# Ordering of the ACT and DVE reads of the query projection in the attention phase of a cross-attention plus soft-MoE kernel

A Trainium2 kernel in raw Bass, reviewed for correctness before it was run.

## The reference

~~~python
import numpy as np
import jax
import jax.numpy as jnp
def _softmax(x, axis=-1):
    return jax.nn.softmax(x, axis=axis)
def _gelu(x):
    return jax.nn.gelu(x, approximate=True)
def _silu(x):
    return jax.nn.silu(x)
def _sigmoid(x):
    return jax.nn.sigmoid(x)
def _layernorm(x, axis=-1, eps=1e-05):
    m = jnp.mean(x, axis=axis, keepdims=True)
    v = jnp.var(x, axis=axis, keepdims=True)
    return (x - m) / jnp.sqrt(v + eps)
def _scatter_add(tgt, idx, src, axis=0):
    return tgt.at[idx].add(src)
def _segment_sum(src, seg, n):
    return jax.ops.segment_sum(src, seg, n)
kernel_name = 'mk_xattn_ffn_d1_seqx_r4_dd884b'
def setup_inputs(seed: int=0):
    np.random.seed(seed)
    _w = jnp.asarray
    def _rec_inputs():
        import jax
        import jax.numpy as jnp
        _rk = jax.random.key(seed)
        x = 7.22e-05 + 1 * jax.random.normal(jax.random.fold_in(_rk, 1), (16, 100, 256), jnp.float32)
        _lenS = 100 - jax.random.randint(jax.random.fold_in(_rk, 7), (16,), 0, max(1, 100 // 4) + 1, jnp.int32)
        _lenS2 = 361 - jax.random.randint(jax.random.fold_in(_rk, 8), (16,), 0, max(1, 361 // 4) + 1, jnp.int32)
        _ctx_1024P = jax.random.normal(jax.random.fold_in(_rk, 11), (16, 16, 256), jnp.float32)
        _ctx_1024c = jax.random.dirichlet(jax.random.fold_in(_rk, 511), 0.3 * jnp.ones((16,), jnp.float32), (16, 361))
        _ctx_1024t = jnp.einsum('bsk,bkd->bsd', _ctx_1024c, _ctx_1024P)
        _ctx_1024t = _ctx_1024t * jax.lax.rsqrt(jnp.mean(jnp.square(_ctx_1024t)) + 1e-12) * 0.953939
        ctx_1024 = 4.13588e-05 + 0.999923 * (_ctx_1024t + 0.3 * jax.random.normal(jax.random.fold_in(_rk, 611), (16, 361, 256), jnp.float32))
        _validS = jnp.arange(100)[None, :] < _lenS[:, None]
        _validS2 = jnp.arange(361)[None, :] < _lenS2[:, None]
        _causal = jnp.tril(jnp.ones((100, 100), dtype=bool))
        mask_Bx1x1xS2_ff1 = jnp.where(jnp.ones((16, 1, 1, 361), dtype=bool), 1.0, 0.0).astype(jnp.float32)
        return (x, ctx_1024, mask_Bx1x1xS2_ff1)
    x, ctx_1024, mask_Bx1x1xS2_ff1 = _rec_inputs()
    def _L0_xattn_setup():
        import jax, jax.numpy as jnp
        import numpy as np
        B, S, D, H = (4, 512, 256, 16)
        HD = D // H
        key = jax.random.key(seed)
        ks = jax.random.split(key, 11)
        scale = 1.0 / np.sqrt(D)
        inp = {'query': jax.random.normal(ks[0], (B, S, D), jnp.float32), 'key': jax.random.normal(ks[1], (B, S, D), jnp.float32), 'value': jax.random.normal(ks[2], (B, S, D), jnp.float32), 'mask': jnp.ones((B, 1, 1, S), jnp.float32), 'wq': jax.random.normal(ks[3], (D, D), jnp.float32) * scale, 'bq': jnp.zeros((D,), jnp.float32), 'wk': jax.random.normal(ks[4], (D, D), jnp.float32) * scale, 'bk': jnp.zeros((D,), jnp.float32), 'wv': jax.random.normal(ks[5], (D, D), jnp.float32) * scale, 'bv': jnp.zeros((D,), jnp.float32), 'wo': jax.random.normal(ks[6], (D, D), jnp.float32) * scale, 'bo': jnp.zeros((D,), jnp.float32)}
        return inp
    _L0_xattn_all = _L0_xattn_setup()
    _L0_xattn_in = {k: v for k, v in _L0_xattn_all.items() if k in ('wq', 'bq', 'wk', 'bk', 'wv', 'bv', 'wo', 'bo')}
    del _L0_xattn_all
    def _L0_ffn_setup():
        import jax, jax.numpy as jnp
        import numpy as np
        B, N, D = (4, 1024, 256)
        E, S, F = (16, 64, 512)
        DO = 256
        EPS = 1e-05
        def _layernorm(x, g, b):
            mu = jnp.mean(x, axis=-1, keepdims=True)
            var = jnp.mean(jnp.square(x - mu), axis=-1, keepdims=True)
            return (x - mu) * jax.lax.rsqrt(var + EPS) * g + b
        key = jax.random.key(seed)
        ks = jax.random.split(key, 8)
        d = {'x': jax.random.normal(ks[0], (B, N, D), dtype=jnp.float32), 'norm_g': jnp.ones((D,), jnp.float32), 'norm_b': jnp.zeros((D,), jnp.float32), 'slot_g': jnp.ones((D,), jnp.float32), 'slot_b': jnp.zeros((D,), jnp.float32), 'scale': jnp.ones((1,), jnp.float32), 'slot_embeds': jax.random.normal(ks[1], (E, S, D), jnp.float32) / np.sqrt(D), 'Wg': jax.random.normal(ks[2], (E, D, F), jnp.float32) * np.sqrt(2.0 / (D + F)), 'bg': jnp.zeros((E, F), jnp.float32), 'Wu': jax.random.normal(ks[3], (E, D, F), jnp.float32) * np.sqrt(2.0 / (D + F)), 'bu': jnp.zeros((E, F), jnp.float32), 'Wd': jax.random.normal(ks[4], (E, F, DO), jnp.float32) * np.sqrt(2.0 / (F + DO)), 'bd': jnp.zeros((E, DO), jnp.float32)}
        return d
    _L0_ffn_all = _L0_ffn_setup()
    _L0_ffn_in = {k: v for k, v in _L0_ffn_all.items() if k in ('norm_g', 'norm_b', 'slot_g', 'slot_b', 'scale', 'slot_embeds', 'Wg', 'bg', 'Wu', 'bu', 'Wd', 'bd')}
    del _L0_ffn_all
    return {'x': x, 'ctx_1024': ctx_1024, 'mask_Bx1x1xS2_ff1': mask_Bx1x1xS2_ff1, 'L0_xattn_wq': _L0_xattn_in['wq'], 'L0_xattn_bq': _L0_xattn_in['bq'], 'L0_xattn_wk': _L0_xattn_in['wk'], 'L0_xattn_bk': _L0_xattn_in['bk'], 'L0_xattn_wv': _L0_xattn_in['wv'], 'L0_xattn_bv': _L0_xattn_in['bv'], 'L0_xattn_wo': _L0_xattn_in['wo'], 'L0_xattn_bo': _L0_xattn_in['bo'], 'L0_ffn_norm_g': _L0_ffn_in['norm_g'], 'L0_ffn_norm_b': _L0_ffn_in['norm_b'], 'L0_ffn_slot_g': _L0_ffn_in['slot_g'], 'L0_ffn_slot_b': _L0_ffn_in['slot_b'], 'L0_ffn_scale': _L0_ffn_in['scale'], 'L0_ffn_slot_embeds': _L0_ffn_in['slot_embeds'], 'L0_ffn_Wg': _L0_ffn_in['Wg'], 'L0_ffn_bg': _L0_ffn_in['bg'], 'L0_ffn_Wu': _L0_ffn_in['Wu'], 'L0_ffn_bu': _L0_ffn_in['bu'], 'L0_ffn_Wd': _L0_ffn_in['Wd'], 'L0_ffn_bd': _L0_ffn_in['bd']}
def reference(x, ctx_1024, mask_Bx1x1xS2_ff1, L0_xattn_wq, L0_xattn_bq, L0_xattn_wk, L0_xattn_bk, L0_xattn_wv, L0_xattn_bv, L0_xattn_wo, L0_xattn_bo, L0_ffn_norm_g, L0_ffn_norm_b, L0_ffn_slot_g, L0_ffn_slot_b, L0_ffn_scale, L0_ffn_slot_embeds, L0_ffn_Wg, L0_ffn_bg, L0_ffn_Wu, L0_ffn_bu, L0_ffn_Wd, L0_ffn_bd):
    import jax
    import jax.numpy as jnp
    def _L0_xattn_ref(query, key, value, mask, wq, bq, wk, bk, wv, bv, wo, bo):
        import jax, jax.numpy as jnp
        import numpy as np
        B, S, D, H = (4, 512, 256, 16)
        HD = D // H
        b = query.shape[0]
        q = query @ wq + bq
        k = key @ wk + bk
        v = value @ wv + bv
        def split_heads(x):
            return x.reshape(b, -1, H, HD).transpose(0, 2, 1, 3)
        q, k, v = (split_heads(q), split_heads(k), split_heads(v))
        score = jnp.einsum('bhqd,bhkd->bhqk', q, k) / jnp.sqrt(jnp.float32(HD))
        score = score + (1.0 - mask) * -1000000000.0
        alpha = jax.nn.softmax(score, axis=-1)
        context = jnp.einsum('bhqk,bhkd->bhqd', alpha, v)
        context = context.transpose(0, 2, 1, 3).reshape(b, -1, D)
        return context @ wo + bo
    def _L0_ffn_ref(x, norm_g, norm_b, slot_g, slot_b, scale, slot_embeds, Wg, bg, Wu, bu, Wd, bd):
        import jax, jax.numpy as jnp
        import numpy as np
        B, N, D = (4, 1024, 256)
        E, S, F = (16, 64, 512)
        DO = 256
        EPS = 1e-05
        def _layernorm(x, g, b):
            mu = jnp.mean(x, axis=-1, keepdims=True)
            var = jnp.mean(jnp.square(x - mu), axis=-1, keepdims=True)
            return (x - mu) * jax.lax.rsqrt(var + EPS) * g + b
        x = _layernorm(x, norm_g, norm_b)
        se = _layernorm(slot_embeds, slot_g, slot_b) * scale
        logits = jnp.einsum('bnd,esd->bnes', x, se)
        dispatch = jax.nn.softmax(logits, axis=1)
        combine = jax.nn.softmax(logits.reshape(x.shape[0], x.shape[1], -1), axis=-1)
        slots = jnp.einsum('bnd,bnes->besd', x, dispatch)
        gate = jax.nn.gelu(jnp.einsum('besd,edf->besf', slots, Wg) + bg[None, :, None, :], approximate=False)
        up = jnp.einsum('besd,edf->besf', slots, Wu) + bu[None, :, None, :]
        eout = jnp.einsum('besf,efo->beso', gate * up, Wd) + bd[None, :, None, :]
        eout = eout.reshape(eout.shape[0], -1, eout.shape[-1])
        return jnp.einsum('bns,bso->bno', combine, eout)
    x = x + _L0_xattn_ref(_layernorm(x, axis=-1), ctx_1024, ctx_1024, mask_Bx1x1xS2_ff1, L0_xattn_wq, L0_xattn_bq, L0_xattn_wk, L0_xattn_bk, L0_xattn_wv, L0_xattn_bv, L0_xattn_wo, L0_xattn_bo)
    x = x + _L0_ffn_ref(_layernorm(x, axis=-1), L0_ffn_norm_g, L0_ffn_norm_b, L0_ffn_slot_g, L0_ffn_slot_b, L0_ffn_scale, L0_ffn_slot_embeds, L0_ffn_Wg, L0_ffn_bg, L0_ffn_Wu, L0_ffn_bu, L0_ffn_Wd, L0_ffn_bd)
    return x
_drawn_inputs = setup_inputs
def setup_inputs(seed=0):
    import zlib
    import numpy as np
    out = dict(_drawn_inputs(seed))
    spreads = {'L0_xattn_bq': (0.0, 0.1),
     'L0_xattn_bk': (0.0, 0.1),
     'L0_xattn_bv': (0.0, 0.1),
     'L0_xattn_bo': (0.0, 0.1),
     'L0_ffn_norm_g': (1.0, 0.2),
     'L0_ffn_norm_b': (0.0, 0.1),
     'L0_ffn_slot_g': (1.0, 0.2),
     'L0_ffn_slot_b': (0.0, 0.1),
     'L0_ffn_bg': (0.0, 0.1),
     'L0_ffn_bu': (0.0, 0.1),
     'L0_ffn_bd': (0.0, 0.1)}
    factors = {}
    for name, (base, spread) in spreads.items():
        noise = np.random.default_rng([zlib.crc32(name.encode()), seed]).standard_normal(out[name].shape)
        drawn = base * np.exp(spread * noise) if base else spread * noise
        out[name] = jnp.asarray(drawn.astype(out[name].dtype))
    for name, factor in factors.items():
        out[name] = (out[name] * factor).astype(out[name].dtype)
    return out
~~~

## The kernel before

This version failed with a data race:

~~~text
PsumBankConflict: PSUM bank conflict (core 0): DVE READ(at_proj0) and the earlier Activation READ(at_proj0) both use PSUM bank 0, partitions 0-31, and nothing orders them: the earlier instruction is Activation instruction #18 and engine DVE is only synchronized with Activation instructions through #17. Two engines may not access one 2048-byte PSUM bank within the same 32-partition quadrant at the same time, reads included and whether or not their bytes overlap (here partitions 0-127 on Activation and 0-127 on DVE): the bank is one single-ported RAM per partition and the hardware does not arbitrate. On trn2 the NEFF runs to completion and NRT reports TRAINIUM_NC_ERROR_TYPE_PSUM_COLLISION (NRT_EXEC_COMPLETED_WITH_ERR, code 1004), a colliding read can return corrupted data and a colliding Activation or DVE write is mostly dropped; measured for every pairing of a PE write, an Activation read or write and a DVE read or write in one block, clean across quadrants and across banks. Order the two with a semaphore wait, or put them on different banks. (neuron-cc's scheduler fences such pairs, in a pass concourse does not run; Tile serializes the accesses to each PSUM bank.)
Prior Instruction I-1717 : ACT Activation out=[dt.float32r@kq_n_set+1286:[[1848, 128], [1, 100]]] in=[dt.float32@at_proj0_set+300:[[512, 128], [1, 100]], dt.float32@bq_set+1:[[2, 128], [1, 1]], 1, 0] func=ActivationFunctionType.Identity  update:S[q_hi]++1
[cut]
~~~

Parts that the change does not touch are left out, as marked.

~~~python
from contextlib import ExitStack
import concourse.bass as bass
from concourse import mybir
ALU = mybir.AluOpType
ACT = mybir.ActivationFunctionType
AX = mybir.AxisListType
F32 = mybir.dt.float32
F32R = mybir.dt.float32r
BF16 = mybir.dt.bfloat16
F16 = mybir.dt.float16
P = 128
BANK = 512
B, N, S, D = 16, 100, 361, 256
H = 16
HD = D // H
SCALE_INV = HD ** 0.5
MASK_ADD = 1e9
LN_EPS = 1e-5
E, SL, F = 16, 64, 512
PRODUCTS = [(0, 0), (1, 0), (0, 1)]
KQ_LOADS = 4 * len(PRODUCTS) + 2
TILE = 64
ROW_MASK = HD * len(PRODUCTS)
ROW_MAX = ROW_MASK + 2
ROWS_A = ROW_MAX
ROWS_B = TILE + ROW_MAX + 2
SW = S + 1
KC, NKC = 121, 3
KLAST = S - KC * (NKC - 1)
HH = H // 2
NPAIR = H // 2
NHALF = 2 * NKC
NBUF = 3
SLOTS = 15
AT = {
# ... lines 36 to 39 left out
    "k": (4, 8), "k_hi": (6, 9), "k_lo": (6, 9), "ln": 3, "xl": 4, "xlT": 7, "xlT_out": 8,
    "q": 9, "q_hi": 10, "q_lo": 10,
}
OW = 3 * HD + 1
V_GROUPS = [(0, 2), (2, 3)]
# ... lines 45 to 58 left out
SC = E * SL // P
SG = SC // 2
BH = B // 2
ROWS = BH * SL
FC = F // P
# ... lines 64 to 67 left out
SLOTS_RT = 6
AT_RT = {
# ... lines 70 to 74 left out
def attention_phase(nc, ctx, a, keep):
# ... lines 76 to 78 left out
    def sb(name, shape, dt):
        return ctx.enter_context(nc.sbuf_tensor(name, shape, dt))
    def sem(name):
        return ctx.enter_context(nc.semaphore(name))
    def psum(name, shape):
        return ctx.enter_context(nc.psum_tensor(name, shape, F32))
# ... lines 85 to 126 left out
    kq_dram = [nc.dram_tensor(f"kq_parts{i}", [D, 2, SW + N], F32, kind="Internal").ap() for i in range(NBUF)]
    mask_dram = nc.dram_tensor("mask_parts", [B, 2, SW], F32, kind="Internal").ap()
# ... lines 129 to 136 left out
    xlT_done, xlT_ready, q_done, k_done, v_done = sem("xlT_done"), sem("xlT_ready"), sem("q_done"), sem("k_done"), sem("v_done")
    k_hi, k_lo, q_hi, q_lo = sem("k_hi"), sem("k_lo"), sem("q_hi"), sem("q_lo")
    parts_stored, kq_in = sem("parts_stored"), [sem(f"kq_in{i}") for i in range(NBUF)]
    v_hi, v_res, v_mid, v_lo = sem("v_hi"), sem("v_res"), sem("v_mid"), sem("v_lo")
# ... lines 141 to 181 left out
        load_ctx(1, 1, ctx_in[1])
        load_ctx(2, 2)
        load_w("o")
        sp.dma_start(x_all[:, 4:B], x[4:B].rearrange("b n d -> n b d")).then_inc(x_in[1], 16)
        sp.wait_ge(mask_done, 1)
        sp.dma_start(mask_dram, mask_p[:].bitcast(F32)).then_inc(mask_stored, 16)
        sp.wait_ge(one_set, 1)
        for i in range(NBUF):
            sp.wait_ge(qt_zero, i + 1)
            for c in range(2):
                row = TILE * c + ROW_MASK
                sp.dma_start(qt[i][row:row + 2, :, N * c:N * c + N].bitcast(F32), one_rows[:].bitcast(F32)).then_inc(qt_set, 16)
        sp.wait_ge(mask_stored, 16)
        def step(b, t, trip):
            out, weights, maxima, values, keys = stages(t)
            if maxima:
                m, i = b + 1, (t + 1) % NBUF
                sp.wait_ge(max_hi, m + 1)
                sp.wait_ge(max_lo, m + 1)
                for c in range(2):
                    for r in range(2):
                        row = TILE * c + ROW_MAX + r
                        sp.dma_start(qt[i][row:row + 1, :, N * c:N * c + N].bitcast(F32), max_p[NPAIR * c:NPAIR * c + NPAIR, r, :].bitcast(F32)).then_inc(maxrow_in, 16)
                if t + 4 < B:
                    sp.wait_ge(v_done, 2 * m + 2)
                    sp.sem_inc(waited, 1)
                    load_ctx(b + 4, (t + 4) % NBUF)
            if keys:
                p, i = b + 3, (t + 3) % NBUF
                sp.wait_ge(k_lo, 2 * p + 2)
                sp.wait_ge(q_lo, 2 * p + 2)
                sp.dma_start(kq_dram[i].rearrange("(c p) r k -> p c r k", p=P), kq_n[:].bitcast(F32)).then_inc(parts_stored, 16)
                if weights:
                    sp.wait_ge(st_done, NHALF * (b + 1))
                if t < 0:
                    sp.wait_ge(kt_set, p + 1)
                    sp.wait_ge(qt_set, 32 * NBUF)
                for c in range(2):
                    rows = slice(TILE * c + ROW_MASK, TILE * c + ROW_MAX)
                    sp.dma_start(kt[i][rows, :, :].bitcast(F32), at(mask_dram, p).rearrange("r (o k) -> r o k", o=1).broadcast_to([2, NPAIR, SW])
                                 ).then_inc(kq_in[i], 16)
                sp.wait_ge(parts_stored, 16 * p + 16)
                by_head = kq_dram[i].rearrange("(h d) r k -> d h r k", d=HD)
                for c in range(2):
                    hs = slice(NPAIR * c, NPAIR * c + NPAIR)
                    for n, (kp, qp) in enumerate(PRODUCTS):
                        rows = slice(TILE * c + HD * n, TILE * c + HD * n + HD)
                        sp.dma_start(kt[i][rows, :, :].bitcast(F32), by_head[:, hs, kp, 0:SW]).then_inc(kq_in[i], 16)
                        sp.dma_start(qt[i][rows, :, N * c:N * c + N].bitcast(F32), by_head[:, hs, qp, SW:SW + N]).then_inc(kq_in[i], 16)
        steps(sp, step)
    @block.gpsimd
    def _(pool):
        def residual(lo, hi):
            nc.gpsimd.tensor_tensor(x1_all[:, lo:hi], x_all[:, lo:hi], bo_v[:].rearrange("p (o d) -> p o d", o=1).broadcast_to([N, hi - lo, D]),
                                    ALU.add).then_inc(base_ready, 1)
        pool.memset(one_rows[:].bitcast(F32), 1.0).then_inc(one_set, 1)
        for i in range(NBUF):
            pool.memset(qt[i][:].bitcast(F32), 0.0).then_inc(qt_zero, 1)
        def step(b, t, trip):
            out, weights, maxima, values, keys = stages(t)
            p, n, m = b + 3, b + 2, b + 1
            if keys:
                pool.wait_ge(ln_mv, p + 1)
                if t >= -2:
                    pool.wait_ge(xl_ready, p)
                pool.sem_inc(waited, 1)
                nc.gpsimd.tensor_scalar(var_eps[:], mv[:, 1:2], LN_EPS, None, ALU.add).then_inc(ln_var, 1)
                pool.wait_ge(ln_var, p + 1)
                nc.gpsimd.tensor_tensor(rstd[:], var_eps[:], neg_half[0:N, :], ALU.pow).then_inc(ln_rstd, 1)
            def value_low(g):
                j0, j1 = V_GROUPS[g]
                kn = KC if j1 < NKC else KLAST
                pool.wait_ge(v_res, 2 * n + g + 1)
                pool.wait_ge(v_mid, 2 * n + g + 1)
                nc.gpsimd.tensor_tensor(v_part(v3[(t + 2) % NBUF], 2, j0, j1, kn), v_heads(v_r, j0, j1, kn),
                                        v_part(v3[(t + 2) % NBUF], 1, j0, j1, kn), ALU.subtract).then_inc(v_lo, 1)
            for i in range(NHALF):
                if weights and i in pool_halves:
                    low_part(nc.gpsimd, pool, b, t, i, p_lo_pool)
                if values and i < 2:
                    value_low(i)
            if t == -2:
                pool.wait_ge(slot_means, SC)
                nc.gpsimd.tensor_scalar(slot_ve[:], slot_mv[:, :, 1], LN_EPS, None, ALU.add).then_inc(slot_var, 1)
                pool.wait_ge(slot_var, 1)
                nc.gpsimd.tensor_tensor(slot_rs[:], slot_ve[:], neg_half[:].broadcast_to([P, SC]), ALU.pow).then_inc(slot_rstd, 1)
            if t == -1:
                pool.wait_ge(bov_ready, 1)
                pool.wait_ge(x_in[0], 16)
                residual(0, 4)
            if t in (0, 1, 2):
                pool.wait_ge(x_in[1], 16)
                residual(4 * t + 4, 4 * t + 8)
            gain, bias = (v[:].rearrange("p (o d) -> p o d", o=1).broadcast_to([P, SC, D]) for v in (slot_g, slot_b))
            if t == B - 3:
                pool.wait_ge(slot_norm, SC)
                pool.wait_ge(slot_gain, 2)
                nc.gpsimd.tensor_tensor(slot[:], slot[:], gain, ALU.mult).then_inc(slot_scaled, 1)
            if t == B - 2:
                pool.wait_ge(slot_scaled, 1)
                nc.gpsimd.tensor_tensor(slot[:], slot[:], bias, ALU.add).then_inc(slot_ready, 1)
        steps(pool, step)
    @block.vector
    def _(dve):
        for i in range(NBUF):
            dve.memset(v3[i][:, :, :, 3 * HD:OW], 1.0).then_inc(ones_set, 1)
        dve.memset(kq_n[:, :, :, S:SW].bitcast(F32), 0.0).then_inc(pad_set, 1)
        dve.memset(mask_p[:, :, S:SW].bitcast(F32), 0.0).then_inc(pad_set, 1)
        for i in range(NBUF):
            for c in range(2):
                one = dve.memset(kt[i][TILE * c + 32:TILE * c + TILE, :, :].bitcast(F32), 1.0)
            one.then_inc(kt_set, 1)
        for i in range(NHALF):
            dve.memset(p_h[i][:, :, N:P], 0.0).then_inc(p_set, 1)
            dve.memset(p_l[i][:, :, N:P], 0.0).then_inc(p_set, 1)
        dve.wait_ge(mask_ld, 16)
        nc.vector.tensor_scalar(mask_f[:], mask_in[:], -1.0, MASK_ADD * SCALE_INV, ALU.add, ALU.mult).then_inc(mask_step, 1)
        dve.wait_ge(mask_step, 1)
        dve.wait_ge(pad_set, 2)
        nc.vector.tensor_copy(mask_p[:, 0, 0:S], mask_f[:]).then_inc(mask_step, 1)
        dve.wait_ge(mask_step, 2)
        nc.vector.tensor_tensor(mask_p[:, 1, 0:S], mask_f[:], mask_p[:, 0, 0:S].bitcast(F32), ALU.subtract).then_inc(mask_done, 1)
        def bias_through_output():
            dve.wait_ge(vec_in, 32)
            nc.vector.tensor_copy(bv_bc[:], bv_col[:].rearrange("p (c o) -> p c o", o=1).broadcast_to([P, 2, N])).then_inc(bvb_ready, 1)
            dve.wait_ge(bvo_done, 1)
            nc.vector.tensor_tensor(bo_v[:], y_ps, bo[:], ALU.add).then_inc(bov_ready, 1)
        def slot_embeddings():
            dve.wait_ge(slot_in, 16 * 6)
            nc.vector.tensor_scalar(slot_g[:], slot_g[:], scale[:], None, ALU.mult).then_inc(slot_gain, 1)
            nc.vector.tensor_scalar(slot_b[:], slot_b[:], scale[:], None, ALU.mult).then_inc(slot_gain, 1)
            for j in range(SC):
                nc.vector.bn_stats(slot_st[:, j, :], slot[:, j, :]).then_inc(slot_stats, 1)
            for j in range(SC):
                dve.wait_ge(slot_stats, j + 1)
                nc.vector.bn_aggr(slot_mv[:, j, :], slot_st[:, j, :]).then_inc(slot_means, 1)
            dve.wait_ge(slot_means, SC)
            dve.wait_ge(slot_rstd, 1)
            for j in range(SC):
                nc.vector.tensor_scalar(slot[:, j, :], slot[:, j, :], slot_mv[:, j, 0:1], slot_rs[:, j:j + 1], ALU.subtract, ALU.mult).then_inc(slot_norm, 1)
        def part(s, b, t, trip):
            out, weights, maxima, values, keys = stages(t)
            p, n, m = b + 3, b + 2, b + 1
            def head_maxima(r):
                dve.wait_ge(s_done, NPAIR * m + r + 1)
                if r == 0 and t >= 0:
                    dve.wait_ge(maxT_done, m)
                nc.vector.tensor_reduce(head_max[:, :, r], rows_ps[0:N, :, 0:S], AX.X, ALU.max).then_inc(max_ready, 1)
            def value_rest(g):
                j0, j1 = V_GROUPS[g]
                kn = KC if j1 < NKC else KLAST
                dve.wait_ge(v_hi, 2 * n + g + 1)
                if t >= -1:
                    dve.wait_ge(v_lo, 2 * n)
                nc.vector.tensor_tensor(v_heads(v_r, j0, j1, kn), v_ps_heads(v_ps[g], kn),
                                        v_part(v3[(t + 2) % NBUF], 0, j0, j1, kn), ALU.subtract).then_inc(v_res, 1)
            for r in range(NPAIR):
                if maxima and s == AT["rows"][r]:
                    head_maxima(r)
            for i in dve_halves:
                if weights and s == AT["low"] + 2 * i:
                    low_part(nc.vector, dve, b, t, i, p_lo_dve)
            if s == AT["ln"] and keys:
                dve.wait_ge(x_in[0 if t < 1 else 1], 16)
                if t >= -2:
                    dve.wait_ge(ln_rstd, p)
                nc.vector.bn_stats(stats[:], at_mid(x_all, p)).then_inc(ln_stats, 1)
                dve.wait_ge(ln_stats, p + 1)
                dve.sem_inc(waited, 1)
                nc.vector.bn_aggr(mv[:], stats[:]).then_inc(ln_mv, 1)
            if s == AT["xl"] and keys:
                dve.wait_ge(ln_rstd, p + 1)
                if t >= -2:
                    dve.wait_ge(xlT_done, p)
                nc.vector.tensor_scalar(xl[:], at_mid(x_all, p), mv[:, 0:1], rstd[:], ALU.subtract, ALU.mult).then_inc(xl_ready, 1)
            if s == AT["sum"] and out:
                dve.wait_ge(pv_done, NHALF * b)
                if t >= 2:
                    dve.wait_ge(att_ready, b - 1)
                for g in range(2):
                    hs = slice(HH * g, HH * g + HH)
                    nc.vector.tensor_reduce(o_sum[:, hs, :], o_ps[g][0:N, :, 0:3 * HD].rearrange("p h (r d) -> p h d r", r=3),
                                            AX.X, ALU.add).then_inc(osum_ready, 1)
                    nc.vector.reciprocal(r_den[:, hs], o_ps[g][0:N, :, 3 * HD]).then_inc(rden_ready, 1)
            if s == AT["att"] and out:
                dve.wait_ge(osum_ready, 2 * b)
                dve.wait_ge(rden_ready, 2 * b)
                if t >= 2:
                    dve.wait_ge(attT_done, b - 1)
                nc.vector.tensor_tensor(att[:].rearrange("n (c p d) -> n p c d", c=2, p=NPAIR), o_sum[:].rearrange("n (p c) d -> n p c d", c=2),
                                        r_den[:].rearrange("n (p c o) -> n p c o", c=2, o=1).broadcast_to([N, NPAIR, 2, HD]),
                                        ALU.mult).then_inc(att_ready, 1)
            for c in range(2):
                if s == AT["k_lo"][c] and keys:
                    dve.wait_ge(k_hi, 2 * p + c + 1)
                    if t >= -2:
                        dve.wait_ge(parts_stored, 16 * p)
                    nc.vector.scalar_tensor_tensor(kq_n[:, c, 1, 0:S], k_ps[c], bk[:, c:c + 1], kq_n[:, c, 0, 0:S].bitcast(F32),
                                                   ALU.add, ALU.subtract).then_inc(k_lo, 1)
            if s == AT["q_lo"] and keys:
                for c in range(2):
                    dve.wait_ge(q_hi, 2 * p + c + 1)
                    nc.vector.scalar_tensor_tensor(kq_n[:, c, 1, SW:SW + N], q_ps[:, c, :], bq[:, c:c + 1], kq_n[:, c, 0, SW:SW + N].bitcast(F32),
                                                   ALU.add, ALU.subtract).then_inc(q_lo, 1)
            if s == AT["x1"] and out:
                dve.wait_ge(y_done, b)
                dve.wait_ge(base_ready, 2 if t == 1 else 4)
                nc.vector.tensor_tensor(at_mid(x1_all, b - 1), y_ps, at_mid(x1_all, b - 1), ALU.add).then_inc(x1_ready, 1)
            if s == AT["max_parts"] and maxima:
                dve.wait_ge(maxT_done, m + 1)
                if t >= 0:
                    dve.wait_ge(maxrow_in, 64 * m)
                nc.vector.tensor_scalar(max_p[:, 0, :], maxT_ps, -1.0, None, ALU.mult).then_inc(max_hi, 1)
                dve.wait_ge(max_hi, m + 1)
                nc.vector.scalar_tensor_tensor(max_p[:, 1, :], maxT_ps, -1.0, max_p[:, 0, :].bitcast(F32), ALU.mult, ALU.subtract).then_inc(max_lo, 1)
            for g in range(2):
                if s == AT["v_res"][g] and values:
                    value_rest(g)
        def step(b, t, trip):
            for s in range(SLOTS):
                part(s + SLOTS, b - 1, t - 1, trip)
                part(s, b, t, trip)
            if t == -3:
                bias_through_output()
            if t == -2:
                slot_embeddings()
        steps(dve, step)
    @block.scalar
    def _(act):
        act.dma_start(x_all[:, 0:4], x[0:4].rearrange("b n d -> n b d")).then_inc(x_in[0], 16)
        act.dma_start(w["q"][:], a["wq"].rearrange("(c p) n -> p c n", p=P)).then_inc(w_in["q"], 16)
        with nc.allow_non_contiguous_dma(reason="three small bias vectors, one value per partition"):
            act.dma_start(bk[:], a["bk"].rearrange("(c p) -> p c", p=P)).then_inc(bias_in, 16)
            act.dma_start(bq[:], a["bq"].rearrange("(c p) -> p c", p=P)).then_inc(bias_in, 16)
            act.dma_start(bv_col[:], a["bv"].rearrange("(c p) -> p c", p=P)).then_inc(vec_in, 16)
        act.dma_start(mask_in[:], mask).then_inc(mask_ld, 16)
        act.dma_start(bo[:], a["bo"].partition_broadcast(N)).then_inc(vec_in, 16)
        act.dma_start(slot[:], a["slot_embeds"].rearrange("(j two) s d -> (two s) j d", two=2)).then_inc(slot_in, 16)
        for t, n, rows in ((slot_g, "slot_g", P), (slot_b, "slot_b", P), (scale, "scale", P), (keep["norm_g"], "norm_g", N), (keep["norm_b"], "norm_b", N)):
            act.dma_start(t[:], a[n].partition_broadcast(rows)).then_inc(slot_in, 16)
        act.wait_ge(bias_in, 32)
        act.wait_ge(pad_set, 2)
        def part(s, b, t, trip):
            out, weights, maxima, values, keys = stages(t)
            p, n, m = b + 3, b + 2, b + 1
            def value_hi(g):
                j0, j1 = V_GROUPS[g]
                kn = KC if j1 < NKC else KLAST
                act.wait_ge(v_done, 2 * n + g + 1)
                if t >= 1:
                    act.wait_ge(pv_done, NHALF * b)
                nc.scalar.activation(v_part(v3[(t + 2) % NBUF], 0, j0, j1, kn), v_ps_heads(v_ps[g], kn), ACT.Copy).then_inc(v_hi, 1)
            def value_mid(g):
                j0, j1 = V_GROUPS[g]
                kn = KC if j1 < NKC else KLAST
                act.wait_ge(v_res, 2 * n + g + 1)
                nc.scalar.activation(v_part(v3[(t + 2) % NBUF], 1, j0, j1, kn), v_heads(v_r, j0, j1, kn), ACT.Copy).then_inc(v_mid, 1)
            for u in range(NHALF):
                if weights and s == AT["exp"] + 2 * u:
                    kn = kc_size(u // 2)
                    act.wait_ge(st_done, NHALF * b + u + 1)
                    if t >= 1:
                        wait_p_lo(act, b - 1, u)
                    nc.scalar.activation(p_f[u][0:kn].rearrange("k (g e) n -> k g (e n)", g=2), cols_ps[0:kn, :, 0:4 * N],
                                         ACT.Exp, scale=1.0 / SCALE_INV).then_inc(p_f_ready, 1)
                    act.wait_ge(p_f_ready, NHALF * b + u + 1)
                    if t >= 1:
                        act.wait_ge(pv_done, NHALF * (b - 1) + u + 1)
                    nc.scalar.activation(p_h[u][0:kn, :, 0:N], p_f[u][0:kn], ACT.Copy).then_inc(p_hi, 1)
            if keys:
                for c in range(2):
                    if s == AT["k_hi"][c]:
                        act.wait_ge(k_done, 2 * p + c + 1)
                        if t >= -2:
                            act.wait_ge(parts_stored, 16 * p)
                        nc.scalar.activation(kq_n[:, c, 0, 0:S], k_ps[c], ACT.Identity, bias=bk[:, c:c + 1]).then_inc(k_hi, 1)
                if s == AT["xlT_out"]:
                    act.wait_ge(xlT_done, p + 1)
                    if t >= -2:
                        act.wait_ge(q_done, p)
                    nc.scalar.activation(xlT[:], xlT_ps, ACT.Copy).then_inc(xlT_ready, 1)
                if s == AT["q_hi"]:
                    act.wait_ge(q_done, p + 1)
                    for c in range(2):
                        nc.scalar.activation(kq_n[:, c, 0, SW:SW + N], q_ps[:, c, :], ACT.Identity, bias=bq[:, c:c + 1]).then_inc(q_hi, 1)
            if out and s == AT["attT_out"]:
                act.wait_ge(attT_done, b)
                if t >= 2:
                    act.wait_ge(y_done, b - 1)
                nc.scalar.activation(attT[:], attT_ps, ACT.Copy).then_inc(attT_ready, 1)
            if values:
                for g in range(2):
                    if s == AT["v_hi"][g]:
                        value_hi(g)
                    if s == AT["v_mid"][g]:
                        value_mid(g)
        def step(b, t, trip):
            for s in range(SLOTS):
                part(s + SLOTS, b - 1, t - 1, trip)
                part(s, b, t, trip)
            if t == B - 1:
                for g in range(SC // 2):
                    act.wait_ge(seT_done, g + 1)
                    nc.scalar.activation(seT[:, :, 2 * g * P:(2 * g + 2) * P], rows_ps[:, g % 2, :].rearrange("p (c s) -> p c s", c=2),
                                         ACT.Copy).then_inc(seT_ready, 1)
        steps(act, step)
    @block.tensor
    def _(pe):
        pe.wait_ge(keep["ident_set"], 2)
        pe.wait_ge(ones_set, NBUF)
        pe.wait_ge(p_set, 2 * NHALF)
        def part(s, b, t, trip):
            out, weights, maxima, values, keys = stages(t)
            p, n, m = b + 3, b + 2, b + 1
            def scores(r):
                if r == 0:
                    turn = trip + (t + 1) // NBUF
                    pe.wait_ge(kq_in[(t + 1) % NBUF], 16 * KQ_LOADS * (turn + 1))
                    if t >= 0:
                        pe.wait_ge(max_lo, m)
                if r >= 1 or t >= 0:
                    pe.wait_ge(max_ready, NPAIR * m + r)
                k, q = kt[(t + 1) % NBUF], qt[(t + 1) % NBUF]
                for c in range(2):
                    rows = slice(TILE * c, TILE * c + ROWS_A)
                    mm = nc.tensor.matmul(rows_ps[0:N, c, 0:SW], q[rows, r, N * c:N * c + N], k[rows, r, :], start=True, stop=True)
                mm.then_inc(s_done, 1)
            def scores_t(u):
                j, kn = u // 2, kc_size(u // 2)
                if u == 0:
                    pe.wait_ge(maxrow_in, 64 * (b + 1))
                if u >= 1 or t >= 1:
                    pe.wait_ge(p_f_ready, NHALF * b + u)
                for e in range(4):
                    r = (u % 2) * 4 + e
                    mm = nc.tensor.matmul(cols_ps[0:kn, e // 2, (e % 2) * 2 * N:(e % 2 + 1) * 2 * N], kt[t % NBUF][0:ROWS_B, r, j * KC:j * KC + kn],
                                          qt[t % NBUF][0:ROWS_B, r, :], start=True, stop=True)
                mm.then_inc(st_done, 1)
            def weighted(i):
                j, kn = i // 2, kc_size(i // 2)
                if i == 0:
                    pe.wait_ge(v_lo, 2 * b + 2)
                    pe.wait_ge(v_mid, 2 * b + 2)
                    if t >= 1:
                        pe.wait_ge(osum_ready, 2 * b)
                        pe.wait_ge(rden_ready, 2 * b)
                wait_p_lo(pe, b, i)
                for e in range(HH):
                    h = (i % 2) * 4 + e // 2 + NPAIR * (e % 2)
                    for part, pt in enumerate((p_h, p_l)):
                        mm = nc.tensor.matmul(o_ps[i % 2][:, e, :], pt[i][0:kn, e, :], v3[t % NBUF][0:kn, j, h, :],
                                              start=(j == 0 and e == 0 and part == 0), stop=(j == NKC - 1 and part == 1),
                                              skip_group_check=True)
                mm.then_inc(pv_done, 1)
            def keys_proj(c):
                if c == 0:
                    if t == -3:
                        pe.wait_ge(w_in["k"], 16)
                    if t < -1:
                        pe.wait_ge(ctx_in[t + 3], 16)
                    else:
                        pe.wait_ge(ctx_in[2], 16 * (p - 1))
                if c == 1 and out:
                    pe.wait_ge(x1_ready, b)
                elif c == 1 and t == -2:
                    pe.wait_ge(bov_ready, 1)
                if values and not (c == 1 and out):
                    pe.wait_ge(v_hi, 2 * n + c + 1)
                    pe.wait_ge(v_res, 2 * n + c + 1)
                cx_p = cx[(t + 3) % NBUF]
                for kc in range(2):
                    mm = nc.tensor.matmul(k_ps[c], w["k"][:, kc, c * P:(c + 1) * P], cx_p[:, kc, :], start=(kc == 0), stop=(kc == 1))
                mm.then_inc(k_done, 1)
            def values_proj(j):
                g = 0 if j < V_GROUPS[0][1] else 1
                kn = kc_size(j)
                if j == 0:
                    if t == -2:
                        pe.wait_ge(w_in["v"], 16)
                    pe.wait_ge(q_lo, 2 * n + 2)
                if g == 1:
                    pe.wait_ge(k_lo, 2 * n + 2)
                    if t == -2:
                        pe.wait_ge(bov_ready, 1)
                cx_n = cx[(t + 2) % NBUF]
                for kc in range(2):
                    mm = nc.tensor.matmul(v_ps[g][0:kn, j - V_GROUPS[g][0], :], cx_n[:, kc, j * KC:j * KC + kn], w["v"][:, kc, :],
                                          start=(kc == 0), stop=(kc == 1))
                if j == V_GROUPS[g][1] - 1:
                    mm.then_inc(v_done, 1)
            for r in range(NPAIR):
                if maxima and s == AT["rows"][r]:
                    scores(r)
            for u in range(NHALF):
                if weights and s == AT["cols"] + 2 * u:
                    scores_t(u)
            if keys:
                for c in range(2):
                    if s == AT["k"][c]:
                        keys_proj(c)
                if s == AT["xlT"]:
                    pe.wait_ge(xl_ready, p + 1)
# ... lines 584 to 643 left out
def routing_phase(nc, ctx, a, keep):
# ... lines 645 to 647 left out
    def sb(name, shape, dt):
        return ctx.enter_context(nc.sbuf_tensor(name, shape, dt))
    def sem(name):
        return ctx.enter_context(nc.semaphore(name))
    def psum(name, shape):
        return ctx.enter_context(nc.psum_tensor(name, shape, F32))
# ... lines 654 to 892 left out
def expert_weights(nc, ctx):
    def sb(name, shape, dt):
        return ctx.enter_context(nc.sbuf_tensor(name, shape, dt))
    def sems(name):
        return [ctx.enter_context(nc.semaphore(f"{name}{e}")) for e in range(2)]
    return {
# ... lines 899 to 906 left out
        "bias_in": ctx.enter_context(nc.semaphore("bias_in")),
# ... lines 908 to 927 left out
DOWN_ORDER = [(0, range(FC - 1)), (2, range(FC - 1)), (0, [FC - 1]), (2, [FC - 1]), (1, range(FC)), (3, range(FC))]
def expert_phase(nc, ctx, a, keep, out):
    acc, xn_all, rz = keep["x1"], keep["xn"], keep["rz"]
    combine_dram, dispatch_dram = keep["combine_dram"], keep["dispatch_dram"]
    def sb(name, shape, dt):
        return ctx.enter_context(nc.sbuf_tensor(name, shape, dt))
    def sem(name):
        return ctx.enter_context(nc.semaphore(name))
    def psum(name, shape):
        return ctx.enter_context(nc.psum_tensor(name, shape, F32))
# ... lines 938 to 1198 left out
def build(nc, a, out):
    with ExitStack() as ctx:
        keep = {
            "x1": ctx.enter_context(nc.sbuf_tensor("x1", [N, B, D], F32)),
            "xn": ctx.enter_context(nc.sbuf_tensor("xn", [N, B, D], F32)),
            "ident": ctx.enter_context(nc.sbuf_tensor("ident", [P, P], F32)),
            "neg_half": ctx.enter_context(nc.sbuf_tensor("neg_half", [P, 1], F32)),
            "ident_set": ctx.enter_context(nc.semaphore("ident_set")),
            "rz": ctx.enter_context(nc.sbuf_tensor("rz", [N, B], F32)),
            "comb_stored": ctx.enter_context(nc.semaphore("comb_stored")),
            "disp_stored": ctx.enter_context(nc.semaphore("disp_stored")),
            "waited": ctx.enter_context(nc.semaphore("waited")),
            "combine_dram": nc.dram_tensor("combine", [SC, P, B, N], F32, kind="Internal").ap(),
            "dispatch_dram": nc.dram_tensor("dispatch", [SC, N, B, P], F32, kind="Internal").ap(),
        }
        zero_set = ctx.enter_context(nc.semaphore("zero_set"))
# ... lines 1215 to 1223 left out
        with ExitStack() as early:
            keep["seT"] = early.enter_context(nc.sbuf_tensor("seT", [P, 2, E * SL], F32, side="right"))
            for n in ("norm_g", "norm_b"):
                keep[n] = early.enter_context(nc.sbuf_tensor(n, [N, D], F32, side="right"))
# ... lines 1228 to 1230 left out
            keep["combT"] = ctx.enter_context(nc.sbuf_tensor("combT", [P, SC, N], F32))
            keep["dispT"] = ctx.enter_context(nc.sbuf_tensor("dispT", [N, E * SL], F32))
# ... lines 1233 to 1236 left out
def kernel(**inputs):
# ... lines 1238 to 1256 left out
    a = {n[3:]: nc.dram_tensor(n, v.shape, mybir.dt.from_np(v.dtype), kind="ExternalInput").ap() for n, v in arrays.items()}
    out = nc.dram_tensor("out_x", (B, N, D), F32, kind="ExternalOutput").ap()
# ... lines 1259 to 1262 left out
~~~

## The change

The query projection of a batch lands in PSUM as two 100-column halves of `q_ps`. ScalarE writes a rounded high part of each half into `kq_n`, and VectorE then writes the remainder as the low part. Both halves lie in one PSUM bank, so VectorE now waits once, for both of ScalarE's high parts, before it reads either half. The semaphores, slots and arithmetic are otherwise unchanged.

~~~diff
--- before.py
+++ after.py
@@ -378,10 +378,10 @@
                         dve.wait_ge(parts_stored, 16 * p)
                     nc.vector.scalar_tensor_tensor(kq_n[:, c, 1, 0:S], k_ps[c], bk[:, c:c + 1], kq_n[:, c, 0, 0:S].bitcast(F32),
                                                    ALU.add, ALU.subtract).then_inc(k_lo, 1)
             if s == AT["q_lo"] and keys:
+                dve.wait_ge(q_hi, 2 * p + 2)
                 for c in range(2):
-                    dve.wait_ge(q_hi, 2 * p + c + 1)
                     nc.vector.scalar_tensor_tensor(kq_n[:, c, 1, SW:SW + N], q_ps[:, c, :], bq[:, c:c + 1], kq_n[:, c, 0, SW:SW + N].bitcast(F32),
                                                    ALU.add, ALU.subtract).then_inc(q_lo, 1)
             if s == AT["x1"] and out:
                 dve.wait_ge(y_done, b)
~~~

## The check

The check is the build for the chip, then a run in the instruction-level simulator with its race detector on. The run must end, and the outputs must be finite and agree with the reference within bounds. The ways it can end:

A. it passes
B. a data race: two accesses to the same memory (SBUF, PSUM or DRAM) that nothing orders, a PSUM bank conflict among them
C. a semaphore race: a wait that different increments can meet, or an increment or clear that is not ordered with a wait and can change what the wait sees
D. deadlock or hang: instructions wait on each other for ever, whether the build finds the cycle, the simulator stops, or the run times out
E. NaN or inf turns up in an output or on the way
F. wrong values: finite, but they differ from the reference by more than the check allows
G. a read of memory that was never written or still holds another tile's data, or an access out of bounds
H. the build refuses the kernel: no space, an operand or instruction that the hardware rules do not allow, or a check of the builder such as low-precision accumulation
I. the chip stops the program with an error

## The review, before the run

**The reported conflict.** ACT instruction #18 reads `at_proj0` at column 300, which is `q_ps[:, 1, :]`. ACT issues 13 DMAs, then `k_hi` c=0, `xlT_out`, `k_hi` c=1 and the two `q_hi`. That makes #17 and #18 the two query halves of the first step, t=-3. The old wait `2 * p + c + 1` let DVE read half 0 after #17 while ACT read half 1 in the same bank.

**The new wait.** `q_hi` rises only on ACT, twice per p. With p=0 DVE waits for 2, which covers #17 and #18. With p=15 it waits for 32, the final count. No other increment can meet this wait.

**Deadlock.** ACT waits `act.wait_ge(q_done, p + 1)` once and issues both activations with nothing between them. Whatever let the first half arrive also lets the second arrive. DVE holds nothing that ACT needs between the two. Safe.

**Next users of the q bank.**
- `values_proj(0)` waits `pe.wait_ge(q_lo, 2 * n + 2)`. Its n is the p of the preceding step, so both DVE reads are over, and both ACT reads with them.
- ACT's next read of those values waits on `v_done`, which is behind that PE write.

**Same shape elsewhere: ACT and DVE both read one PE result.**
- `k_hi`/`k_lo`: the waits show `k_ps[0]` sharing a bank with `v_ps[0]`, and `k_ps[1]` with `v_ps[1]` and `y_ps`. One ACT read per bank precedes the DVE read through `k_hi, 2 * p + c + 1`. Safe.
- `v_hi`/`v_res`: one bank per g, ordered by `v_hi, 2 * n + g + 1`. `keys_proj` waits for both before it overwrites, except c=1 with `out`, which waits `x1_ready`. That exception relies on the y matmul having waited for the values, in lines not shown.
- `xlT_out`: only ACT reads it, and the failing run got past it in the first step.
- `rows_ps`: DVE reads and PE waits `max_ready`. The `max_lo` wait in `scores(0)` covers `maxT_ps`.
- `cols_ps`: only ACT reads, and PE waits `p_f_ready`.
- `o_ps`: only DVE reads in the shown code, and `weighted(0)` waits `osum_ready` and `rden_ready`.

**SBUF around the change.** `kq_n` is reused only after `parts_stored, 16 * p`, waited earlier in the step by ACT at `k_hi` and by DVE at `k_lo`. SP stores it after `k_lo` and `q_lo` reach `2 * p + 2`. The DVE subtraction still reads a high part that ACT has finished.

**DMA counts.** `kq_in` gets 2 mask loads plus 12 part loads, which is 14 and equals `KQ_LOADS`. `maxrow_in` gets 4 × 16 = 64 per batch. `qt_set` gets 6 × 16 = 96 = `32 * NBUF`. All agree with their waits.

**Numerics and build.** Operands, shapes and dtypes are unchanged. Each `scalar_tensor_tensor` takes one tensor from PSUM, which the Trainium skill's PSUM page allows. Only a wait has moved, so the values cannot change.

**Least trusted place.** The failing run stopped in the first attention step, so every later step, the routing phase and the expert phase ran under no bank check there. The PSUM page says two readers of one bank and quadrant collide even on disjoint columns. A logits bank read by both DVE (max or subtract) and ACT (exp) in routing with nothing to order the two reads would fail the same way, as would a y read beside another reader in the second projection bank that nothing orders with it. The code that decides this is left out. In the attention code that is shown, no second instance of the fault turns up.

Chances: A 0.66, B 0.20, C 0.02, D 0.03, E 0.01, F 0.05, G 0.01, H 0.01, I 0.01.

Forecast: A

## The result

The version deadlocked.

~~~text
DeadlockException: Deadlock detected!
simulate(): machine quiescent with 43 timeline(s) still parked — deadlock:
  core 0 I-1131: parked on SemWait { wait: SyncWait { sync_type: semaphore, id: 141, ant_name: Some("base_ready"), wait_mode: sem_ge_imm, wait_value: Some(4), wait_reg: None }, receive_overhead_ns: 7 }
  core 0 I-1133: parked on DeviceAcquire { device: Engine { engine: DVE, component: WAIT_STAGE }, role: OTHER, parts: DeviceParts { mask: 65535, mode: 0 } }
  core 0 I-1135: parked on DeviceAcquire { device: Engine { engine: DVE, component: WAIT_STAGE }, role: OTHER, parts: DeviceParts { mask: 65535, mode: 0 } }
  core 0 I-1137: parked on DeviceAcquire { device: Engine { engine: DVE, component: WAIT_STAGE }, role: OTHER, parts: DeviceParts { mask: 65535, mode: 0 } }
  core 0 I-1902: parked on SemWait { wait: SyncWait { sync_type: semaphore, id: 150, ant_name: Some("k_done"), wait_mode: sem_ge_imm, wait_value: Some(12), wait_reg: None }, receive_overhead_ns: 4 }
  core 0 I-219: parked on SemWait { wait: SyncWait { sync_type: semaphore, id: 167, ant_name: Some("max_hi"), wait_mode: sem_ge_imm, wait_value: Some(4), wait_reg: None }, receive_overhead_ns: 0 }
  core 0 I-3045: parked on DeviceAcquire { device: Engine { engine: PE, component: WAIT_STAGE }, role: OTHER, parts: DeviceParts { mask: 65535, mode: 0 } }
  core 0 I-3045: parked on SemWait { wait: SyncWait { sync_type: semaphore, id: 182, ant_name: Some("x1_ready"), wait_mode: sem_ge_imm, wait_value: Some(2), wait_reg: None }, receive_overhead_ns: 29 }
  core 0 I-3046: parked on DeviceAcquire { device: Engine { engine: PE, component: WAIT_STAGE }, role: OTHER, parts: DeviceParts { mask: 65535, mode: 0 } }
  core 0 I-3048: parked on DeviceAcquire { device: Engine { engine: PE, component: WAIT_STAGE }, role: OTHER, parts: DeviceParts { mask: 65535, mode: 0 } }
  core 0 I-3049: parked on DeviceAcquire { device: Engine { engine: PE, component: WAIT_STAGE }, role: OTHER, parts: DeviceParts { mask: 65535, mode: 0 } }
  core 0 I-3051: parked on DeviceAcquire { device: Engine { engine: PE, component: WAIT_STAGE }, role: OTHER, parts: DeviceParts { mask: 65535, mode: 0 } }
  core 0 I-3052: parked on DeviceAcquire { device: Engine { engine: PE, component: WAIT_STAGE }, role: OTHER, parts: DeviceParts { mask: 65535, mode: 0 } }
  core 0 I-3053: parked on DeviceAcquire { device: Engine { engine: PE, component: WAIT_STAGE }, role: OTHER, parts: DeviceParts { mask: 65535, mode: 0 } }
[cut]
~~~

## The repair

A later version passed the same check. Against the failing version:

~~~diff
--- before.py
+++ after.py
@@ -379,19 +379,19 @@
                     nc.vector.scalar_tensor_tensor(kq_n[:, c, 1, 0:S], k_ps[c], bk[:, c:c + 1], kq_n[:, c, 0, 0:S].bitcast(F32),
                                                    ALU.add, ALU.subtract).then_inc(k_lo, 1)
             if s == AT["q_lo"] and keys:
                 dve.wait_ge(q_hi, 2 * p + 2)
                 for c in range(2):
                     nc.vector.scalar_tensor_tensor(kq_n[:, c, 1, SW:SW + N], q_ps[:, c, :], bq[:, c:c + 1], kq_n[:, c, 0, SW:SW + N].bitcast(F32),
                                                    ALU.add, ALU.subtract).then_inc(q_lo, 1)
             if s == AT["x1"] and out:
                 dve.wait_ge(y_done, b)
-                dve.wait_ge(base_ready, 2 if t == 1 else 4)
+                dve.wait_ge(base_ready, 1 if t < 3 else 4)
                 nc.vector.tensor_tensor(at_mid(x1_all, b - 1), y_ps, at_mid(x1_all, b - 1), ALU.add).then_inc(x1_ready, 1)
             if s == AT["max_parts"] and maxima:
                 dve.wait_ge(maxT_done, m + 1)
                 if t >= 0:
                     dve.wait_ge(maxrow_in, 64 * m)
                 nc.vector.tensor_scalar(max_p[:, 0, :], maxT_ps, -1.0, None, ALU.mult).then_inc(max_hi, 1)
                 dve.wait_ge(max_hi, m + 1)
                 nc.vector.scalar_tensor_tensor(max_p[:, 1, :], maxT_ps, -1.0, max_p[:, 0, :].bitcast(F32), ALU.mult, ALU.subtract).then_inc(max_lo, 1)
             for g in range(2):
~~~

## Why

The fault is the wait in front of the residual add on DVE: `dve.wait_ge(base_ready, 2 if t == 1 else 4)`. It was already in the version before the change. That version stopped at a bank conflict in its first step and never reached this line.

**Supply.** In the code shown, only Pool's `residual` raises `base_ready`, once per call.
- `residual(0, 4)` at t=-1 makes it 1.
- `residual(4 * t + 4, 4 * t + 8)` at t=0, 1 and 2 makes it 2, 3 and 4.

The fourth increment stands near the end of Pool's step t=2, behind the `low_part` and `value_low` calls of that step.

**Demand.** At t=1 DVE asks for 2, which Pool gives at the end of step 0. At t=2 it asks for 4, which Pool gives only at the end of the same step t=2.

**Step of the stop.** The values agree on b=2.
- `x1_ready` 2 is `x1_ready, b` in `keys_proj(1)`.
- `k_done` 12 is `2 * p + c + 1` with p=5, c=1.
- `max_hi` 4 is `m + 1` with m=3.

Only one x1 add is done, so the parked `base_ready` 4 is the second add, at t=2.

**The ring, in code order.**
- DVE, step 2: the x1 add stands behind the `base_ready` wait, and later DVE instructions are parked at `WAIT_STAGE` behind it.
- PE, step 2: `keys_proj(1)` at slot 8 waits for `x1_ready` 2. `scores_t(5)` comes later, because it sits at `AT["cols"] + 2 * 5`, and slots start at 0.
- ACT, step 2: the c=1 `k_hi` at slot 9 waits for `k_done` 12 from that PE projection. The `exp` of u=5, at slot 10 or later, follows it and also needs that `scores_t`.
- Pool, step 2: the parts it computes from this step's weights come first, and the fourth `residual` comes after them.

So DVE waits for Pool's step end, and the ring closes if Pool waits in that step for work that is queued behind PE's wait for DVE. `x_in[1]` is not the cause, since DVE's `ln` at t=1 already waited for it.

**What is open.** The list is cut before any Pool wait. `pool_halves`, the body of `low_part` and the slot of x1 are left out. Which Pool line stops is therefore not shown. A late half in `low_part` fits best.

**The repair.** One line changes: `dve.wait_ge(base_ready, 1 if t < 3 else 4)`. At t=1 and t=2 the add touches batches `b - 1` = 0 and 1, both inside `residual(0, 4)`, which is increment 1. From t=3 the wait for 4 asks for work that Pool ends in step 2, at least one step back.

This is a cure. The ordering that the data need is kept, the later Pool blocks write other batches, and the later version passed.

The merged `q_hi` wait has nothing to do with the deadlock. It stays in the repaired version, and it removed the earlier conflict: the run now reached step 2 without that report.

## On a chip

Yes, it would hang on a chip as well, because the ring lies in the program's own semaphore waits and no timing can satisfy them. The Trainium skill's page on debugging hangs lists an unsatisfiable set of semaphore waits as a cause of a hang and describes the execution timeout that ends it; no chip run is shown.

## The review in hindsight

The deadlock check covered only the moved line: "DVE holds nothing that ACT needs between the two. Safe." That holds for the moved wait, but it was the only check for a ring. `base_ready` is never counted, although "DMA counts" works out three other semaphores.

The review came close when it noted that `keys_proj` c=1 "waits `x1_ready`". It did not ask what the x1 add itself waits for. The shown code has `2 if t == 1 else 4` on DVE and `residual` on Pool at t=-1, 0, 1, 2. Counting 1, 2, 3, 4 shows that the t=2 wait needs an increment from the end of Pool's own step t=2, behind that step's weight work.

The least trusted place rightly said that the failing run had stopped in the first step. It drew from this only that later bank conflicts were unchecked, and gave a deadlock 0.03. The account of the query reads and of instructions #17 and #18 was right.

## What to carry to other kernels

When a fix removes an early stop, everything after that stop is unproven for every kind of fault, deadlock included, so count each semaphore again over the first steps. For each wait in a software pipeline, write down which increment it needs and where in the producer's step that increment stands; a mid-step wait on an increment at the end of another engine's same step is suspect. Where one engine's compute instructions raise a semaphore in order, check whether a wait for the final count asks for more than its reader needs. The higher count can still be needed, as for DMAs that share a semaphore or for two engines that read one PSUM bank, as with `q_hi` here.
